# A change to a kernel

A Trainium2 kernel in Tile for eight cores. Each change is traced through the code before it is run; then its result is given, and at the end why.

## The inputs

From the reference program:

~~~python
kernel_name = 'mk_adj_preln_d2_adj_r2_7ee320'
~~~

The reference program's inputs, by name, type and shape, before any split over the cores:

~~~text
x: bfloat16 [8192, 128]
adj: bfloat16 [8192, 8192]
L0_gnn_W: bfloat16 [128, 128]
L0_gnn_b: bfloat16 [128]
L1_gnn_gcn_w: bfloat16 [128, 128]
L1_gnn_gcn_b: bfloat16 [128]
L1_gnn_ln_g: bfloat16 [128]
L1_gnn_ln_b: bfloat16 [128]
L1_gnn_w_in: bfloat16 [128, 512]
L1_gnn_conv_w: bfloat16 [256, 4]
L1_gnn_conv_b: bfloat16 [256]
L1_gnn_w_xp: bfloat16 [256, 40]
L1_gnn_w_dt: bfloat16 [8, 256]
L1_gnn_b_dt: bfloat16 [256]
L1_gnn_A_log: bfloat16 [256, 16]
L1_gnn_D_skip: bfloat16 [256]
L1_gnn_w_out: bfloat16 [256, 128]
~~~

## The kernel

This version passes the check below. Lines that stand in the diff are not repeated here, as marked.

~~~python
from collections import deque
import numpy as np
import concourse.bass as bass
import concourse.tile as tile
from concourse import mybir
from concourse.masks import make_identity
BF = mybir.dt.bfloat16
F32 = mybir.dt.float32
AF = mybir.ActivationFunctionType
ALU = mybir.AluOpType
PSUM = bass.MemoryType.PSUM
def input_shard_spec():
    return {}
def kernel(tc, ins, outs):
    nc = tc.nc
    V, S, G, T = nc.vector, nc.scalar, nc.gpsimd, nc.tensor
    x, adj, out = ins["x"], ins["adj"], outs[0]
    W0, b0 = ins["L0_gnn_W"], ins["L0_gnn_b"]
    gcn_w, gcn_b = ins["L1_gnn_gcn_w"], ins["L1_gnn_gcn_b"]
    ln_g, ln_b = ins["L1_gnn_ln_g"], ins["L1_gnn_ln_b"]
    w_in, conv_w, conv_b = ins["L1_gnn_w_in"], ins["L1_gnn_conv_w"], ins["L1_gnn_conv_b"]
    w_xp, w_dt, b_dt = ins["L1_gnn_w_xp"], ins["L1_gnn_w_dt"], ins["L1_gnn_b_dt"]
# ... lines 23 to 29 stand in the diff
    rv = [nc.dram_tensor(f"rv{b}", [4, 16, 8, 128], BF, kind="Internal") for b in range(8)]
    bcr = [nc.dram_tensor(f"bcr{b}", [32, 8, 128], BF, kind="Internal") for b in range(8)]
    oall = [nc.dram_tensor(f"oall{b}", [8, 128, 128], BF, kind="Internal") for b in range(8)]
    mask_c = nc.inline_tensor(np.array([[0.0]] + [[1.0]] * 7, np.float32))
    per = tc.alloc_tile_pool(name="per", bufs=1)
    big = tc.alloc_tile_pool(name="big", bufs=1)
    BB = 64 * 128 * 2
    adjT = [big.tile([128, 64, NB[w] * 128], BF, name=f"adjT{w}", offset=waves[w][0] * BB) for w in range(NW)]
    haloT = per.tile([128, 64, 24], BF, name="haloT")
    h2all = per.tile([128, 8, 1024], BF, name="h2all")
    x1 = per.tile([128, 8, 128], F32, name="x1")
    ident = per.tile([128, 128], BF, name="ident")
    identf = per.tile([128, 128], F32, name="identf")
    yr = [per.tile([128, 2, 128], BF, name=f"yr{b}") for b in range(8)]
    drecv = [y[0:8, :, :].rearrange("p h t -> p (h t)").bitcast(F32) for y in yr]
    epsc = per.tile([128, 2], F32, name="epsc")
    WT = per.tile([128, 128], BF, name="WT")
    gw = per.tile([128, 128], BF, name="gw")
    b0bc = per.tile([128, 128], BF, name="b0bc")
    Wk = per.tile([128, 4, 256], BF, name="Wk")
    wz = per.tile([128, 256], BF, name="wz")
    wxp = per.tile([128, 2, 40], BF, name="wxp")
    wbc = per.tile([128, 2, 32], BF, name="wbc")
    wdt = per.tile([8, 256], BF, name="wdt")
    wo = per.tile([128, 2, 128], BF, name="wo")
    vec = per.tile([128, 14], F32, name="vec")
    vb = per.tile([128, 9], BF, name="vb")
    Asc = per.tile([128, 4], F32, name="Asc")
    mask = per.tile([128, 1], F32, name="mask")
    selY = per.tile([128, 32], BF, name="selY")
    Cm = per.tile([128, 128], BF, name="Cm")
    J1 = per.tile([128, 128], BF, name="J1")
    dinv_own = per.tile([128, 8], F32, name="dinv_own")
    dinv = per.tile([128, 8, 8], F32, name="dinv")
    h3h = per.tile([128, 24], BF, name="h3h")
    SO = 7 * BB
    wnat = big.tile([128, 128], BF, name="wnat", offset=SO)
    wxc = big.tile([128, 256], BF, name="wxc", offset=SO + 256)
    cwb = big.tile([128, 1024], BF, name="cwb", offset=SO + 768)
    av = big.tile([128, 4], BF, name="av", offset=SO + 2816)
    ae = big.tile([128, 4], F32, name="ae", offset=SO + 2848)
    gb, gv, bv = vec[:, 0:1], vec[:, 1:2], vec[:, 2:3]
    cb, ncb, zb, nzb, bdt, Dk = vec[:, 3:5], vec[:, 5:7], vec[:, 7:9], vec[:, 9:11], vec[:, 11:13], vb[:, 5:7]
    hp = tc.alloc_tile_pool(name="hp", bufs=1)
    hall = hp.tile([128, 8, 1024], BF, name="hall")
    xo = hp.tile([128, 8, 128], BF, name="xo")
# ... lines 76 to 82 stand in the diff
        V.memset(epsc[:, 0:1], 1e-5)
        V.memset(epsc[:, 1:2], 1e-9)
        V.memset(J1[:], 1.0 / 128)
        def rstd(dst, src, eps):
            S.activation(dst, src, AF.Ln, bias=epsc[:, 0:1] if eps == 1e-5 else epsc[:, 1:2])
            S.activation(dst, dst, AF.Exp, scale=-0.5)
        lp = tc.alloc_tile_pool(name="ln0", bufs=1)
        xv = x[:, :].rearrange("(b c p) m -> c p b m", c=8, p=128)
        nc.sync.dma_start(out=xo[:], in_=xv[bass.ds(pid, 1)].rearrange("c p b m -> (c p) b m"))
        def layer0_norm():
            st = lp.tile([128, 8, 6], F32, name="st")
            mv = lp.tile([128, 8, 2], F32, name="mv")
            nb = lp.tile([128, 8], F32, name="nb")
            for b in range(8):
                V.bn_stats(out=st[:, b, :], in_=xo[:, b, :])
                V.bn_aggr(out=mv[:, b, :], in_=st[:, b, :])
            rstd(mv[:, :, 1], mv[:, :, 1], 1e-5)
            V.scalar_tensor_tensor(nb[:], mv[:, :, 0], -1.0, mv[:, :, 1], op0=ALU.mult, op1=ALU.mult)
            for b in range(8):
                S.activation(h0[:, b, :], xo[:, b, :], AF.Relu, bias=nb[:, b:b + 1], scale=mv[:, b, 1:2])
            inc = cc.remote_dma_broadcast_einops(hall[:], h0[:].rearrange("p b f -> p (b f)"),
# ... lines 104 to 110 stand in the diff
            q.dma_start(out=wxc[:], in_=w_in[:, 0:256])
            q.dma_start(out=wz[:], in_=w_in[:, 256:512])
            q.dma_start(out=gw[:], in_=gcn_w[:, :])
            q.dma_start(out=wxp[:], in_=w_xp[:, :].rearrange("(h p) c -> p h c", h=2))
# ... lines 115 to 121 stand in the diff
            q.dma_start(out=vb[:, 3:5], in_=conv_b[:].rearrange("(h p) -> p h", h=2))
            q.dma_start(out=vb[:, 5:7], in_=D_skip[:].rearrange("(h p) -> p h", h=2))
            q.dma_start(out=vb[:, 7:9], in_=b_dt[:].rearrange("(h p) -> p h", h=2))
# ... lines 125 to 133 stand in the diff
            cwv = cwb[:].rearrange("p (c k) -> p k c", k=4)
            for k in range(4):
                G.tensor_tensor(Wk[:, k, :], wxc[:], cwv[:, k, :], op=ALU.mult)
            for h in range(2):
                for w in range(2):
                    G.tensor_copy(wbc[:, h, :].rearrange("p (g w i) -> p w g i", g=4, w=2)[:, w, :, :],
                                  wxp[:, h, 8 + 16 * w:24 + 16 * w].rearrange("p (g i) -> p g i", g=4))
            G.tensor_tensor(Cm[:], ident[:], J1[:], op=ALU.subtract)
            idv = ident[:].rearrange("p (g d) -> p g d", g=4)
            G.tensor_add(selY[:], idv[:, 0, :], idv[:, 1, :])
            G.tensor_add(selY[:], selY[:], idv[:, 2, :])
            G.tensor_add(selY[:], selY[:], idv[:, 3, :])
            G.tensor_copy(vec[:, 0:3], vb[:, 0:3])
            G.tensor_copy(bdt, vb[:, 7:9])
            S.activation(ae[:], av[:], AF.Exp)
            G.tensor_scalar(Asc[:], ae[:], -1.0, 0.0, op0=ALU.mult, op1=ALU.add)
        def setup_bias(ps):
            lb = vb[:, 2:3]
            for h in range(2):
                for tap in range(4):
                    T.matmul(ps[:, h:h + 1], lhsT=Wk[:, tap, h * 128:(h + 1) * 128], rhs=lb, start=(tap == 0), stop=(tap == 3))
            for h in range(2):
                T.matmul(ps[:, 2 + h:3 + h], lhsT=wz[:, h * 128:(h + 1) * 128], rhs=lb, start=True, stop=True)
            V.tensor_tensor(cb, ps[:, 0:2], vb[:, 3:5], op=ALU.add)
            V.tensor_copy(zb, ps[:, 2:4])
            V.tensor_scalar(ncb, cb, -1.0, 0.0, op0=ALU.mult, op1=ALU.add)
            V.tensor_scalar(nzb, zb, -1.0, 0.0, op0=ALU.mult, op1=ALU.add)
        adv = adj[:, :].rearrange("(b c p) m -> c b p m", c=8, p=128)
        adh = adj[:, :].rearrange("(a q) m -> a q m", q=128)
        acc0 = tc.alloc_tile_pool(name="acc0", bufs=1, space=PSUM)
        a0 = acc0.tile([128, 8, 128], F32, name="a0")
        npool = tc.alloc_tile_pool(name="nat", bufs=5)
        sm = tc.alloc_tile_pool(name="sm", bufs=2)
        tps = tc.alloc_tile_pool(name="tp", bufs=2, space=PSUM)
        dps = tc.alloc_tile_pool(name="dps", bufs=2, space=PSUM)
        def hblk(c, b):
            return hall[:, c, b * 128:(b + 1) * 128]
        def arhs(q, b):
            w, j = wof[b]
            return adjT[w][:, q, j * 128:(j + 1) * 128]
        started = set()
        def mm0(s, ib):
            for c in range(8):
                bank = ib // 4
                first = bank not in started
                started.add(bank)
                T.matmul(a0[:, ib, :], lhsT=hblk(c, s), rhs=arhs(s * 8 + c, ib),
                         start=first, stop=(s == 7 and c == 7), skip_group_check=True)
        pend = deque()
        def drain(n):
            while pend and n > 0:
                mm0(*pend.popleft())
                n -= 1
        dps_t = {}
        dsums = {}
# ... lines 189 to 202 stand in the diff
            acc = dsums[b][:, kc:kc + 1]
            jk = x1[:].rearrange("p b f -> p (b f)").bitcast(BF)
            if kc == 3:
                V.tensor_scalar(jk[:, 0:512], nt[:, 0:512], 1.0, 0.0, op0=ALU.mult, op1=ALU.add, accum_out=dsums[b][:, 3:4])
                d2 = sm.tile([128, 1], F32, name="dp2")
                dsums[b, 2] = d2
# ... lines 209 to 230 stand in the diff
            dsend = sm.tile([1, 128], F32, name="dsend")
            V.tensor_copy(dsend[:], dr[0:1, 0:128])
            inc = cc.remote_dma_broadcast_einops(drecv[b], dsend[:], remote_sem=sems[1 + b],
                                                 repeat="R p c -> S (R p) c")
            cc.wait_inc(sems[1 + b], inc, acquire=[drecv[b]])
        def recv_d(b):
            dr = dps_t[b]
            T.transpose(dr[:, 128:136], drecv[b], identf[0:8, 0:8])
            V.tensor_copy(dinv[:, b, :], dr[:, 128:136])
            for c in range(8):
                V.tensor_scalar(hblk(c, b), hblk(c, b), dinv[:, b, c:c + 1], 0.0, op0=ALU.mult, op1=ALU.add)
            if b == 7:
                return
            for s in range(b + 1):
# ... lines 245 to 311 stand in the diff
                sl = slice(p * 256, p * 256 + 256)
# ... lines 313 to 377 stand in the diff
                for j in range(nb_):
# ... lines 379 to 393 stand in the diff
                                       op0=ALU.add, op1=ALU.mult)
            dbc = ps.tile([128, 2, 256], F32, name="dbc", tag="D")
            for h in range(2):
                T.matmul(dbc[0:8, 0, 0:n], lhsT=wxp[:, h, 0:8], rhs=u[:, h, 0:nb_, :], start=(h == 0), stop=(h == 1))
            for h in range(2):
                T.matmul(dbc[0:32, 1, 0:n], lhsT=wbc[:, h, :], rhs=u[:, h, 0:nb_, :], start=(h == 0), stop=(h == 1))
# ... lines 400 to 521 stand in the diff
    per.release()
~~~

## The check

Each version is built for the chip and then run in the instruction-level simulator with its race detector on. The run must end, and the outputs must be finite and agree with the reference within bounds. A version can fail by a data race, a semaphore race, a deadlock, NaN or inf, wrong values, a read of memory that it has not written, or a refusal by the build. The simulator fills memory that was never written with NaN and refuses most reads of bytes that still belong to an earlier tile. Tile gives a tile its slot at its first write; tiles of one tag take their slots in the order in which the code first writes them, while other ready work may be reordered; a deadlock over slots is found when the kernel is built. The race detector takes semaphore waits and drains, with what follows from them, as order. Queue order serves between TensorE's matmuls and transposes, except in the row-tile case below; on another engine it does not order a compute instruction's write after an earlier compute instruction's read, whatever the distance. It also counts as data races, when nothing orders them, two engines on one PSUM bank and 32-partition quadrant, reads included; two matmuls from different row tiles of one tiling mode into one bank and quadrant; and two Pool instructions in which different Q7 cores both read or both write the same 16 partitions, the cores being counted from each operand's start partition. A wait on an engine's compute instruction covers its earlier compute instructions. Most reads of SBUF or PSUM bytes last written under another tensor's name are refused, padding included.

## Change 1, to the kernel above

~~~diff
--- before.py
+++ after.py
@@ -23,7 +23,7 @@
     A_log, D_skip, w_out = ins["L1_gnn_A_log"], ins["L1_gnn_D_skip"], ins["L1_gnn_w_out"]
     S.preload_act_table_set("natural_log_exp_and_others")
     pid = nc.sync.partition_id()
-    waves = [[0], [1, 2], [3, 4], [5, 6], [7]]
+    waves = [[0], [1], [2, 3], [4, 5], [6, 7]]
     NW = len(waves)
     wof = {b: (w, j) for w, bl in enumerate(waves) for j, b in enumerate(bl)}
     NB = [len(bl) for bl in waves]
@@ -76,7 +76,7 @@
     h0 = hp.tile([128, 8, 128], BF, name="h0")
     shared = [hall[:], h2all[:]] + [y[:] for y in yr]
     shared += [t[:, :, :, :] for t in rv] + [t[:, :, :] for t in bcr] + [t[:, :, :] for t in oall]
-    with tc.collective(replica_groups=[list(range(8))], shared_outs=shared, sems=13 + 4 * 8) as cc:
+    with tc.collective(replica_groups=[list(range(8))], shared_outs=shared, sems=13 + 4 * 8) as cc, tc.manual_schedule():
         sems = list(cc.sems)
         make_identity(nc, ident[:])
         make_identity(nc, identf[:])
@@ -104,7 +104,7 @@
                                                  remote_sem=sems[0], repeat="R p c -> S p R c")
             cc.wait_inc(sems[0], inc, acquire=[hall[:]])
         def load_weights():
-            q = nc.sync
+            q = nc.gpsimd
             q.dma_start(out=wnat[:], in_=W0[:, :])
             q.dma_start(out=b0bc[:], in_=b0[:].unsqueeze(0).to_broadcast([128, 128]))
             q.dma_start(out=cwb[:], in_=conv_w[:, :].rearrange("c k -> (c k)").unsqueeze(0).to_broadcast([128, 1024]))
@@ -115,7 +115,7 @@
             q.dma_start(out=wdt[:], in_=w_dt[:, :])
             q.dma_start(out=wo[:], in_=w_out[:, :].rearrange("(h p) c -> p h c", h=2))
         def load_vecs():
-            q = nc.sync
+            q = nc.gpsimd
             q.dma_start(out=vb[:, 0:1], in_=gcn_b[:].unsqueeze(1))
             q.dma_start(out=vb[:, 1:2], in_=ln_g[:].unsqueeze(1))
             q.dma_start(out=vb[:, 2:3], in_=ln_b[:].unsqueeze(1))
@@ -125,9 +125,9 @@
             Av = A_log[:, :].rearrange("(h s p) (g i) -> s h g p i", h=2, s=8, g=4)
             for g in range(4):
                 for h in range(2):
-                    q.dma_start(out=av[g * 32 + h * 16:g * 32 + h * 16 + 16, :],
+                    nc.sync.dma_start(out=av[g * 32 + h * 16:g * 32 + h * 16 + 16, :],
                                 in_=Av[bass.ds(pid, 1), h, g, :, :].rearrange("s p i -> (s p) i"))
-            q.dma_start(out=mask[:], in_=mask_c[bass.ds(pid, 1), :].to_broadcast([128, 1]))
+            nc.sync.dma_start(out=mask[:], in_=mask_c[bass.ds(pid, 1), :].to_broadcast([128, 1]))
         def setup_compute(ps):
             T.transpose(ps[:, 0:64].bitcast(BF), wnat[:], ident[:])
             V.tensor_copy(WT[:], ps[:, 0:64].bitcast(BF))
@@ -189,14 +189,14 @@
         def load(b, kc):
             nt = npool.tile([128, 2048], BF, name="nt")
             cs = slice(kc * 2048, kc * 2048 + 2048)
-            if b < 8:
-                nc.sync.dma_start(out=nt[:], in_=adv[bass.ds(pid, 1), b, :, cs].rearrange("a p m -> (a p) m"))
-            else:
-                nc.sync.dma_start(out=nt[0:3, :], in_=adh[bass.ds((pid + 63) % 64, 1), 125:128, cs].rearrange("a p m -> (a p) m"))
-                for bb in range(1, 8):
-                    nc.sync.dma_start(out=nt[3 * bb:3 * bb + 3, :],
-                                      in_=adh[bass.ds(pid + 8 * bb - 1, 1), 125:128, cs].rearrange("a p m -> (a p) m"))
+            nc.sync.dma_start(out=nt[:], in_=adv[bass.ds(pid, 1), b, :, cs].rearrange("a p m -> (a p) m"))
             return nt
+        hnat = big.tile([24, 8192], BF, name="hnat", offset=6 * BB)
+        def load_halo():
+            nc.sync.dma_start(out=hnat[0:3, :], in_=adh[bass.ds((pid + 63) % 64, 1), 125:128, :].rearrange("a p m -> (a p) m"))
+            for bb in range(1, 8):
+                nc.sync.dma_start(out=hnat[3 * bb:3 * bb + 3, :],
+                                  in_=adh[bass.ds(pid + 8 * bb - 1, 1), 125:128, :].rearrange("a p m -> (a p) m"))
         def degree(b, kc, nt):
             if kc == 0:
                 dsums[b] = sm.tile([128, 4], F32, name="dp")
@@ -209,22 +209,28 @@
                 S.activation(jk[:, 512:2048], nt[:, 512:2048], AF.Copy, accum_out=d2[:])
             else:
                 S.activation(jk, nt[:], AF.Copy, accum_out=acc)
+        pts = {}
         def transp(b, kc, nt):
+            pt = tps.tile([128, 16, 128], BF, name="pt")
+            pts[b, kc] = pt
             rows = 128 if b < 8 else 24
-            pt = tps.tile([128, 16, 128], BF, name="pt")
             for c in range(16):
-                T.transpose(pt[:, c, 0:rows], nt[0:rows, c * 128:(c + 1) * 128], ident[0:rows, 0:rows])
+                o = c * 128 + (kc * 2048 if b == 8 else 0)
+                T.transpose(pt[:, c, 0:rows], nt[0:rows, o:o + 128], ident[0:rows, 0:rows])
+        def evac(b, kc):
+            pt = pts.pop((b, kc))
             qs = slice(kc * 16, kc * 16 + 16)
             if b < 8:
                 w, j = wof[b]
                 V.tensor_copy(adjT[w][:, qs, j * 128:(j + 1) * 128], pt[:])
             else:
                 V.tensor_copy(haloT[:, qs, :], pt[:, :, 0:24])
-        def send_d(b):
+        def sum_d(b):
             dsum = sm.tile([128, 1], F32, name="dsum")
             V.tensor_reduce(out=dsum[:], in_=dsums[b][:], op=ALU.add, axis=mybir.AxisListType.X)
             V.tensor_tensor(dsum[:], dsum[:], dsums[b, 2][:], op=ALU.add)
             rstd(dinv_own[:, b:b + 1], dsum[:], 1e-9)
+        def send_d(b):
             dr = dps.tile([128, 136], F32, name="dr")
             dps_t[b] = dr
             T.matmul(dr[0:1, 0:128], lhsT=dinv_own[:, b:b + 1], rhs=identf[:], start=True, stop=True)
@@ -245,67 +251,70 @@
                 pend.append((s, b))
             for ib in range(b):
                 pend.append((b, ib))
-        seq = [(b, kc) for b in (0, 8, 1, 2, 3, 4, 5, 6, 7) for kc in range(4)]
         nts = {}
-        li = 0
-        def load_next():
-            nonlocal li
-            if li < len(seq):
-                if seq[li][0] == 8:
-                    for kc in range(4):
-                        nts[seq[li]] = load(*seq[li])
-                        li += 1
-                        break
-                else:
-                    nts[seq[li]] = load(*seq[li])
-                    li += 1
-        for _ in range(4):
-            load_next()
+        order = [(b, kc) for b in range(8) for kc in range(4)]
+        nload = 0
+        def load_upto(n):
+            nonlocal nload
+            while nload < min(n, 32):
+                nts[order[nload]] = load(*order[nload])
+                nload += 1
         layer0_norm()
+        load_upto(4)
+        load_halo()
         load_weights()
-        for (b, kc) in seq:
-            while (b, kc) not in nts:
-                load_next()
+        for t, (b, kc) in enumerate(order):
+            load_upto(t + 1)
             nt = nts.pop((b, kc))
+            if kc == 0 and b > 0:
+                sum_d(b - 1)
+            degree(b, kc, nt)
             transp(b, kc, nt)
-            if b < 8:
-                degree(b, kc, nt)
-            if b == 1 and kc == 0:
+            if kc == 0 and b > 0:
+                send_d(b - 1)
+            evac(b, kc)
+            load_upto(t + 5)
+            if t == 3:
                 load_vecs()
-            prev = {1: 0}.get(b, b - 1) if 1 <= b < 8 else None
-            if b == 2 and kc == 0:
+                for k2 in range(4):
+                    transp(8, k2, hnat)
+                    evac(8, k2)
+            if b == 2 and kc == 3:
                 setup_compute(dps.tile([128, 136], F32, name="dr"))
-            if b == 3 and kc == 0:
+            if b == 3 and kc == 3:
                 setup_bias(dps.tile([128, 136], F32, name="dr"))
-            if prev is not None:
-                if kc == 0:
-                    send_d(prev)
-                if kc == 2:
-                    recv_d(prev)
-            drain((len(pend) + 3) // 4 if kc >= 2 else (len(pend) + 1) // 2)
+            if kc == 2 and b > 0:
+                recv_d(b - 1)
+            left = {0: 2, 1: 1, 2: 4, 3: 3}[kc]
+            drain((len(pend) + left - 1) // left)
+        sum_d(7)
+        while len(pend) > 4:
+            drain(1)
         send_d(7)
         drain(100)
         for s in range(7):
             mm0(s, 7)
         recv_d(7)
-        tps_done = tps
-        ep = sm
         st = lp.tile([128, 8, 6], F32, name="st1")
         mv = lp.tile([128, 8, 2], F32, name="mv1")
         nb = lp.tile([128, 8], F32, name="nb1")
         h2 = h0
-        def epi(b):
-            s0 = ep.tile([128, 128], BF, name="s0")
-            S.activation(s0[:], a0[:, b, :], AF.Copy)
+        s0s = {}
+        def epi_a(b):
+            s0s[b] = sm.tile([128, 128], BF, name="s0")
+            S.activation(s0s[b][:], a0[:, b, :], AF.Copy)
+        def epi_b(b):
             po = dps.tile([128, 136], F32, name="dr")
-            T.matmul(po[:, 0:128], lhsT=s0[:], rhs=WT[:], start=True, stop=True)
-            tmp = ep.tile([128, 128], F32, name="tmp")
+            T.matmul(po[:, 0:128], lhsT=s0s[b][:], rhs=WT[:], start=True, stop=True)
+            tmp = sm.tile([128, 128], F32, name="tmp")
             V.scalar_tensor_tensor(tmp[:], po[:, 0:128], dinv_own[:, b:b + 1], b0bc[:], op0=ALU.mult, op1=ALU.add)
             V.scalar_tensor_tensor(x1[:, b, :], tmp[:], 0.0, xo[:, b, :], op0=ALU.max, op1=ALU.add)
             V.bn_stats(out=st[:, b, :], in_=x1[:, b, :])
             V.bn_aggr(out=mv[:, b, :], in_=st[:, b, :])
+        def epi_c(b):
             rstd(mv[:, b, 1:2], mv[:, b, 1:2], 1e-5)
             V.scalar_tensor_tensor(nb[:, b:b + 1], mv[:, b, 0:1], -1.0, mv[:, b, 1:2], op0=ALU.mult, op1=ALU.mult)
+        def epi_d(b):
             S.activation(h2[:, b, :], x1[:, b, :], AF.Relu, bias=nb[:, b:b + 1], scale=mv[:, b, 1:2])
             if b % 2 == 1:
                 p = b // 2
@@ -313,65 +322,68 @@
                 inc = cc.remote_dma_broadcast_einops(h2all[:, :, sl], h2[:, b - 1:b + 1, :].rearrange("p b f -> p (b f)"),
                                                      remote_sem=sems[9 + p], repeat="R p c -> S p R c")
                 cc.wait_inc(sems[9 + p], inc, acquire=[h2all[:, :, sl]])
-        for ib in range(8):
-            mm0(7, ib)
-            if ib >= 1:
-                epi(ib - 1)
-        epi(7)
+        for t in range(11):
+            if t < 8:
+                mm0(7, t)
+                epi_a(t)
+            if 0 <= t - 1 < 8:
+                epi_b(t - 1)
+            if 0 <= t - 2 < 8:
+                epi_c(t - 2)
+            if 0 <= t - 3 < 8:
+                epi_d(t - 3)
         for pool in (dps, tps, sm, npool, acc0, lp, hp):
             pool.release()
         fr = tc.alloc_tile_pool(name="fr", bufs=1)
         keep = tc.alloc_tile_pool(name="keep", bufs=1)
         sc = tc.alloc_tile_pool(name="sc", bufs=2)
         ps = tc.alloc_tile_pool(name="ps1", bufs=1, space=PSUM)
-        def norm_front(a1ap, n, out_h3):
-            s1 = fr.tile([128, 256], BF, name="s1")
-            S.activation(s1[:, 0:n], a1ap, AF.Copy)
-            hps = ps.tile([128, 256], F32, name="hps", tag="H", bufs=2)
-            T.matmul(hps[:, 0:n], lhsT=gw[:], rhs=s1[:, 0:n], start=True, stop=True)
-            hr = fr.tile([128, 256], BF, name="hr")
-            S.activation(hr[:, 0:n], hps[:, 0:n], AF.Relu, bias=gb)
-            yield
-            cen = ps.tile([128, 256], F32, name="cen", tag="H", bufs=2)
-            T.matmul(cen[:, 0:n], lhsT=Cm[:], rhs=hr[:, 0:n], start=True, stop=True)
-            sq = fr.tile([128, 256], BF, name="sq")
-            S.activation(sq[:, 0:n], cen[:, 0:n], AF.Square)
-            var = ps.tile([128, 256], F32, name="var", tag="H", bufs=2)
-            T.matmul(var[:, 0:n], lhsT=J1[:], rhs=sq[:, 0:n], start=True, stop=True)
-            rs = fr.tile([128, 256], F32, name="rs")
-            rstd(rs[:, 0:n], var[:, 0:n], 1e-5)
-            yield
-            V.scalar_tensor_tensor(out_h3, cen[:, 0:n], gv, rs[:, 0:n], op0=ALU.mult, op1=ALU.mult)
-        def halo_front():
-            a1 = ps.tile([128, 2, 128], F32, name="a1")
+        uD, sz = {}, {}
+        def front(w):
+            bl, nb_ = waves[w], NB[w]
+            n = nb_ * 128
+            m = n + 24 if w == 0 else n
+            a1 = ps.tile([128, 256], F32, name="a1")
             for q in range(64):
                 b, c = q // 8, q % 8
-                T.matmul(a1[:, 0, 0:24], lhsT=h2all[:, c, b * 128:(b + 1) * 128], rhs=haloT[:, q, :],
+                T.matmul(a1[:, 0:n], lhsT=h2all[:, c, b * 128:(b + 1) * 128], rhs=adjT[w][:, q, :],
                          start=(q == 0), stop=(q == 63))
-            hf = fr.tile([128, 24], F32, name="hf")
-            for _ in norm_front(a1[:, 0, 0:24], 24, hf[:]):
-                pass
-            V.tensor_scalar(hf[:, 0:3], hf[:, 0:3], bv, mask[:, 0:1], op0=ALU.add, op1=ALU.mult)
-            V.tensor_scalar(hf[:, 0:3], hf[:, 0:3], bv, 0.0, op0=ALU.subtract, op1=ALU.add)
-            V.tensor_copy(h3h[:], hf[:])
-        uD, sz, us = {}, {}, {}
-        def front(w):
-            nb_ = NB[w]
-            n = nb_ * 128
-            a1 = ps.tile([128, 2, 128], F32, name="a1")
-            a1f = a1[:].rearrange("p b t -> p (b t)")
-            for q in range(64):
-                b, c = q // 8, q % 8
-                T.matmul(a1f[:, 0:n], lhsT=h2all[:, c, b * 128:(b + 1) * 128], rhs=adjT[w][:, q, :],
-                         start=(q == 0), stop=(q == 63))
-                if q % 32 == 31:
+                if q == 31:
                     yield
+            if w == 0:
+                a1h = ps.tile([128, 256], F32, name="a1h", tag="H", bufs=2)
+                for q in range(64):
+                    b, c = q // 8, q % 8
+                    T.matmul(a1h[:, 0:24], lhsT=h2all[:, c, b * 128:(b + 1) * 128], rhs=haloT[:, q, :],
+                             start=(q == 0), stop=(q == 63))
+            yield
+            s1 = fr.tile([128, 256], BF, name="s1")
+            S.activation(s1[:, 0:n], a1[:, 0:n], AF.Copy)
+            if w == 0:
+                S.activation(s1[:, n:m], a1h[:, 0:24], AF.Copy)
+            hps = ps.tile([128, 256], F32, name="hps", tag="H", bufs=2)
+            T.matmul(hps[:, 0:m], lhsT=gw[:], rhs=s1[:, 0:m], start=True, stop=True)
+            hr = fr.tile([128, 256], BF, name="hr")
+            S.activation(hr[:, 0:m], hps[:, 0:m], AF.Relu, bias=gb)
+            cen = ps.tile([128, 256], F32, name="cen", tag="H", bufs=2)
+            T.matmul(cen[:, 0:m], lhsT=Cm[:], rhs=hr[:, 0:m], start=True, stop=True)
+            sq = fr.tile([128, 256], BF, name="sq")
+            S.activation(sq[:, 0:m], cen[:, 0:m], AF.Square)
+            var = ps.tile([128, 256], F32, name="var", tag="H", bufs=2)
+            T.matmul(var[:, 0:m], lhsT=J1[:], rhs=sq[:, 0:m], start=True, stop=True)
+            rs = fr.tile([128, 256], F32, name="rs")
+            rstd(rs[:, 0:m], var[:, 0:m], 1e-5)
+            yield
             h3 = fr.tile([128, 2, 131], BF, name="h3")
-            for j, b in enumerate(waves[w]):
-                G.tensor_copy(h3[:, j, 0:3], h3h[:, b * 3:b * 3 + 3])
-            gen = norm_front(a1f[:, 0:n], n, h3[:, 0:nb_, 3:131])
-            for _ in gen:
-                yield
+            if w == 0:
+                hf = fr.tile([128, 24], F32, name="hf")
+                V.scalar_tensor_tensor(hf[:], cen[:, n:m], gv, rs[:, n:m], op0=ALU.mult, op1=ALU.mult)
+                V.tensor_scalar(hf[:, 0:3], hf[:, 0:3], bv, mask[:, 0:1], op0=ALU.add, op1=ALU.mult)
+                V.tensor_scalar(hf[:, 0:3], hf[:, 0:3], bv, 0.0, op0=ALU.subtract, op1=ALU.add)
+                V.tensor_copy(h3h[:], hf[:])
+            V.scalar_tensor_tensor(h3[:, 0:nb_, 3:131], cen[:, 0:n].rearrange("p (j t) -> p j t", t=128), gv,
+                                   rs[:, 0:n].rearrange("p (j t) -> p j t", t=128), op0=ALU.mult, op1=ALU.mult)
+            V.tensor_copy(h3[:, 0:nb_, 0:3], h3h[:, bl[0] * 3:bl[0] * 3 + nb_ * 3].rearrange("p (j r) -> p j r", r=3))
             xc = ps.tile([128, 2, 2, 128], F32, name="xc")
             zp = ps.tile([128, 2, 2, 128], F32, name="zp")
             for h in range(2):
@@ -379,15 +391,15 @@
                     for tap in range(4):
                         T.matmul(xc[:, h, j, :], lhsT=Wk[:, tap, h * 128:(h + 1) * 128], rhs=h3[:, j, tap:tap + 128],
                                  start=(tap == 0), stop=(tap == 3))
-            for h in range(2):
-                T.matmul(zp[:, h, 0:nb_, :], lhsT=wz[:, h * 128:(h + 1) * 128], rhs=h3[:, 0:nb_, 3:131], start=True, stop=True)
             e1 = fr.tile([128, 2, 2, 128], F32, name="e1")
             e1v = e1[:, :, 0:nb_, :]
             for h in range(2):
                 S.activation(e1[:, h, 0:nb_, :], xc[:, h, 0:nb_, :], AF.Exp, scale=-1.0, bias=ncb[:, h:h + 1])
-            yield
             S.activation(e1v, e1v, AF.Ln, bias=1.0)
             S.activation(e1v, e1v, AF.Exp, scale=-1.0)
+            for h in range(2):
+                T.matmul(zp[:, h, 0:nb_, :], lhsT=wz[:, h * 128:(h + 1) * 128], rhs=h3[:, 0:nb_, 3:131], start=True, stop=True)
+            yield
             u = fr.tile([128, 2, 2, 128], BF, name="u")
             for h in range(2):
                 V.scalar_tensor_tensor(u[:, h, 0:nb_, :], xc[:, h, 0:nb_, :], cb[:, h:h + 1], e1[:, h, 0:nb_, :],
@@ -400,122 +412,151 @@
             dtr = fr.tile([8, 256], BF, name="dtr")
             S.activation(dtr[:, 0:n], dbc[0:8, 0, 0:n], AF.Copy)
             bcs = fr.tile([32, 2, 128], BF, name="bcs")
-            V.tensor_copy(bcs[:, 0:nb_, :], dbc[0:32, 1, 0:n].rearrange("p (j t) -> p j t", t=128))
-            for j, b in enumerate(waves[w]):
+            S.activation(bcs[:, 0:nb_, :], dbc[0:32, 1, 0:n].rearrange("p (j t) -> p j t", t=128), AF.Copy)
+            for j, b in enumerate(bl):
                 sm_ = sems[14 + 4 * b]
                 inc = cc.remote_dma_broadcast_einops(bcr[b][:, :, :], bcs[:, j, :], remote_sem=sm_, repeat="R p t -> S p R t")
                 cc.wait_inc(sm_, inc, acquire=[bcr[b][:, :, :]])
-            yield
             dtp = ps.tile([128, 2, 256], F32, name="dtp", tag="D")
             for h in range(2):
                 T.matmul(dtp[:, h, 0:n], lhsT=wdt[:, h * 128:(h + 1) * 128], rhs=dtr[:, 0:n], start=True, stop=True)
             ab = fr.tile([128, 2, 256], F32, name="ab")
-            rl = fr.tile([128, 2, 256], F32, name="rl")
+            rl = fr.tile([128, 2, 256], F32, name="rl", tag="e1")
             for h in range(2):
                 S.activation(ab[:, h, 0:n], dtp[:, h, 0:n], AF.Abs, bias=bdt[:, h:h + 1])
             S.activation(ab[:, :, 0:n], ab[:, :, 0:n], AF.Exp, scale=-1.0)
-            for h in range(2):
-                V.tensor_scalar(rl[:, h, 0:n], dtp[:, h, 0:n], bdt[:, h:h + 1], 0.0, op0=ALU.add, op1=ALU.max)
             S.activation(ab[:, :, 0:n], ab[:, :, 0:n], AF.Ln, bias=1.0)
             yield
+            for h in range(2):
+                V.tensor_scalar(rl[:, h, 0:n], dtp[:, h, 0:n], bdt[:, h:h + 1], 0.0, op0=ALU.add, op1=ALU.max)
             dtw = fr.tile([128, 4, 2, 128], BF, name="dtw")
             V.tensor_tensor(dtw[:, 0:2, 0:nb_, :], ab[:, :, 0:n].rearrange("p h (j t) -> p h j t", t=128),
                             rl[:, :, 0:n].rearrange("p h (j t) -> p h j t", t=128), op=ALU.add)
             V.tensor_tensor(dtw[:, 2:4, 0:nb_, :], dtw[:, 0:2, 0:nb_, :], u[:, :, 0:nb_, :], op=ALU.mult)
-            for j, b in enumerate(waves[w]):
+            for j, b in enumerate(bl):
                 sm_ = sems[13 + 4 * b]
                 inc = cc.remote_dma_broadcast_einops(rv[b][:, :, :, :], dtw[:, :, j, :], remote_sem=sm_,
                                                      rearrange="R (S p) q t -> S q p R t", sizes=dict(p=16))
                 cc.wait_inc(sm_, inc, acquire=[rv[b][:, :, :, :]])
+            e2 = fr.tile([128, 2, 2, 128], F32, name="e2", tag="e1")
+            e2v = e2[:, :, 0:nb_, :]
+            for h in range(2):
+                S.activation(e2[:, h, 0:nb_, :], zp[:, h, 0:nb_, :], AF.Exp, scale=-1.0, bias=nzb[:, h:h + 1])
+            S.activation(e2v, e2v, AF.Ln, bias=1.0)
+            S.activation(e2v, e2v, AF.Exp, scale=-1.0)
             yield
             uD[w] = keep.tile([128, 2, nb_, 128], BF, name=f"uD{w}")
             sz[w] = keep.tile([128, 2, nb_, 128], BF, name=f"sz{w}")
             for h in range(2):
-                G.tensor_tensor(uD[w][:, h, :, :], u[:, h, 0:nb_, :], Dk[:, h:h + 1].unsqueeze(2).to_broadcast([128, nb_, 128]), op=ALU.mult)
-            e2 = fr.tile([128, 2, 2, 128], F32, name="e2", tag="e1")
-            e2v = e2[:, :, 0:nb_, :]
-            for h in range(2):
-                S.activation(e2[:, h, 0:nb_, :], zp[:, h, 0:nb_, :], AF.Exp, scale=-1.0, bias=nzb[:, h:h + 1])
-            S.activation(e2v, e2v, AF.Ln, bias=1.0)
-            S.activation(e2v, e2v, AF.Exp, scale=-1.0)
-            for h in range(2):
                 V.scalar_tensor_tensor(sz[w][:, h, :, :], zp[:, h, 0:nb_, :], zb[:, h:h + 1], e2[:, h, 0:nb_, :],
                                        op0=ALU.add, op1=ALU.mult)
-        hprev = [None] * 4
-        def scan(w):
-            nb_ = NB[w]
-            for j, b in enumerate(waves[w]):
-                rvv = rv[b][:, :, :, :].rearrange("(x h) p r t -> (h p) x (r t)", x=2)
-                bcv = bcr[b][:, :, :].rearrange("(g w i) r t -> g w i (r t)", w=2, g=4)
+            for h in range(2):
+                G.tensor_tensor(uD[w][:, h, :, :], u[:, h, 0:nb_, :], Dk[:, h:h + 1].unsqueeze(2).to_broadcast([128, nb_, 128]), op=ALU.mult)
+            yield
+        hst = {}
+        blk = {}
+        def scan_load(b):
+            rvv = rv[b][:, :, :, :].rearrange("(x h) p r t -> (h p) x (r t)", x=2)
+            bcv = bcr[b][:, :, :].rearrange("(g w i) r t -> g w i (r t)", w=2, g=4)
+            dwt = sc.tile([128, 2, 1024], BF, name="dwt")
+            BC = big.tile([128, 2, 4, 1024], BF, name=f"BC{b}", offset=(b % 2) * 2 * BB)
+            for wq in range(2):
+                for g in range(4):
+                    nc.sync.dma_start(out=BC[g * 32:g * 32 + 32, wq, :, :],
+                                      in_=bcv[g, wq].unsqueeze(0).to_broadcast([32, 4, 1024]))
+                if wq == 0:
+                    for g in range(4):
+                        nc.sync.dma_start(out=dwt[g * 32:g * 32 + 32, :, :], in_=rvv)
+            blk[b] = (dwt, BC)
+        ats, hcs, bbs = {}, {}, {}
+        def step_exp(n):
+            b, i = n // 4, n % 4
+            ats[n] = big.tile([128, 1024], F32, name=f"a{n}", offset=BB + (n % 2) * 4096)
+            S.activation(ats[n][:], blk[b][0][:, 0, :], AF.Exp, scale=Asc[:, i:i + 1])
+        def on_pool(n):
+            return n % 5 in (1, 3)
+        def step_bb(n, eng):
+            b, i = n // 4, n % 4
+            bbs[n] = sc.tile([128, 1024], BF, name="bb")
+            eng.tensor_tensor(bbs[n][:], blk[b][0][:, 1, :], blk[b][1][:, 0, i, :], op=ALU.mult)
+        def step_scan(n):
+            b, i = n // 4, n % 4
+            if n not in bbs:
+                step_bb(n, V)
+            if b % 2 == 0:
+                h_ = sc.tile([128, 1024], BF, name=f"h{i}", bufs=1)
+            else:
+                h_ = big.tile([128, 1024], BF, name=f"hb{n}", offset=BB + 8192 + i * 2048)
+            init = 0.0 if b == 0 else hst[n - 4][:, 1023:1024]
+            V.tensor_tensor_scan(h_[:], ats[n][:], bbs[n][:], init, op0=ALU.mult, op1=ALU.add)
+            hst[n] = h_
+            hcs[n] = sc.tile([128, 1024], BF, name="hc")
+            G.tensor_tensor(hcs[n][:], h_[:], blk[b][1][:, 1, i, :], op=ALU.mult)
+        yps = {}
+        def step_y(n):
+            b, i = n // 4, n % 4
+            if i == 0:
+                yps[b] = ps.tile([32, 2, 512], F32, name="yp")
+            yp = yps[b]
+            for q in range(2):
+                T.matmul(yp[:, q, :], lhsT=selY[:], rhs=hcs[n][:, q * 512:(q + 1) * 512], start=(i == 0), stop=(i == 3))
+            if i == 3:
                 ysb = sc.tile([32, 8, 128], BF, name="ysb", bufs=1)
-                dwt = sc.tile([128, 2, 1024], BF, name="dwt")
-                dtt, wt = dwt[:, 0, :], dwt[:, 1, :]
-                BC = big.tile([128, 2, 4, 1024], BF, name=f"BC{b}", offset=(b % 2) * BB)
-                for g in range(4):
-                    nc.sync.dma_start(out=dwt[g * 32:g * 32 + 32, :, :], in_=rvv)
-                for wq in range(2):
-                    for g in range(4):
-                        nc.sync.dma_start(out=BC[g * 32:g * 32 + 32, wq, :, :],
-                                          in_=bcv[g, wq].unsqueeze(0).to_broadcast([32, 4, 1024]))
-                yp = ps.tile([32, 2, 512], F32, name="yp")
-                for i in range(4):
-                    a = big.tile([128, 1024], F32, name=f"a{b}_{i}", offset=2 * BB + (i % 2) * 4096)
-                    S.activation(a[:], dtt, AF.Exp, scale=Asc[:, i:i + 1])
-                    bb = sc.tile([128, 1024], BF, name="bb", bufs=1)
-                    V.tensor_tensor(bb[:], wt, BC[:, 0, i, :], op=ALU.mult)
-                    if b % 2 == 0:
-                        h_ = sc.tile([128, 1024], BF, name=f"h{i}", bufs=1)
-                    else:
-                        h_ = big.tile([128, 1024], BF, name=f"hb{b}_{i}", offset=2 * BB + 8192 + i * 2048)
-                    init = 0.0 if hprev[i] is None else hprev[i][:, 1023:1024]
-                    V.tensor_tensor_scan(h_[:], a[:], bb[:], init, op0=ALU.mult, op1=ALU.add)
-                    hprev[i] = h_
-                    hc = sc.tile([128, 1024], BF, name="hc")
-                    G.tensor_tensor(hc[:], h_[:], BC[:, 1, i, :], op=ALU.mult)
-                    for q in range(2):
-                        T.matmul(yp[:, q, :], lhsT=selY[:], rhs=hc[:, q * 512:(q + 1) * 512],
-                                 start=(i == 0), stop=(i == 3))
-                    if i == 3:
-                        S.activation(ysb[:].rearrange("p r t -> p (r t)"),
-                                     yp[:].rearrange("p q t -> p (q t)"), AF.Copy)
-                        sm_ = sems[15 + 4 * b]
-                        inc = cc.remote_dma_broadcast_einops(yr[b][:], ysb[:], remote_sem=sm_,
-                                                             rearrange="R (h p) S t -> S (R p) h t", sizes=dict(h=2))
-                        cc.wait_inc(sm_, inc, acquire=[yr[b][:]])
-                    yield
-        def tail(w):
-            nb_ = NB[w]
-            for j, b in enumerate(waves[w]):
-                gt = fr.tile([128, 2, 128], BF, name="gt")
-                V.tensor_tensor(gt[:], yr[b][:], uD[w][:, :, j, :], op=ALU.add)
-                V.tensor_tensor(gt[:], gt[:], sz[w][:, :, j, :], op=ALU.mult)
-                op_ = ps.tile([128, 128], F32, name="op", tag="D")
-                for h in range(2):
-                    T.matmul(op_[:], lhsT=gt[:, h, :], rhs=wo[:, h, :], start=(h == 0), stop=(h == 1))
-                ob = fr.tile([128, 128], BF, name="ob")
-                V.tensor_tensor(ob[:], op_[:], x1[:, b, :], op=ALU.add)
-                sm_ = sems[16 + 4 * b]
-                inc = cc.remote_dma_broadcast_einops(oall[b][:, :, :], ob[:], remote_sem=sm_, repeat="R p f -> S R p f")
-                cc.wait_inc(sm_, inc, acquire=[oall[b][:, :, :]])
-                nc.sync.dma_start(out=out[b * 1024:(b + 1) * 1024, :].rearrange("(p r) f -> p (r f)", p=128),
-                                  in_=oall[b][:, :, :].rearrange("r p c -> (r p c)").rearrange("(q z) -> q z", q=128))
-        def run(gen):
-            for _ in gen:
-                pass
-        halo_front()
-        run(front(0))
-        run(front(1))
-        for w in range(NW):
-            nxt = front(w + 2) if w + 2 < NW else None
-            for n, _ in enumerate(scan(w)):
-                if n == 1 and w >= 1:
-                    tail(w - 1)
-                if nxt is not None:
-                    for _ in range(2 if NB[w] == 1 else 1):
-                        next(nxt, None)
-            if nxt is not None:
-                run(nxt)
-        tail(NW - 1)
+                S.activation(ysb[:].rearrange("p r t -> p (r t)"), yp[:].rearrange("p q t -> p (q t)"), AF.Copy)
+                sm_ = sems[15 + 4 * b]
+                inc = cc.remote_dma_broadcast_einops(yr[b][:], ysb[:], remote_sem=sm_,
+                                                     rearrange="R (h p) S t -> S (R p) h t", sizes=dict(h=2))
+                cc.wait_inc(sm_, inc, acquire=[yr[b][:]])
+        def tail(b):
+            w, j = wof[b]
+            gt = fr.tile([128, 2, 128], BF, name="gt")
+            V.tensor_tensor(gt[:], yr[b][:], uD[w][:, :, j, :], op=ALU.add)
+            V.tensor_tensor(gt[:], gt[:], sz[w][:, :, j, :], op=ALU.mult)
+            op_ = ps.tile([128, 128], F32, name="op", tag="D")
+            for h in range(2):
+                T.matmul(op_[:], lhsT=gt[:, h, :], rhs=wo[:, h, :], start=(h == 0), stop=(h == 1))
+            ob = fr.tile([128, 128], BF, name="ob")
+            V.tensor_tensor(ob[:], op_[:], x1[:, b, :], op=ALU.add)
+            sm_ = sems[16 + 4 * b]
+            inc = cc.remote_dma_broadcast_einops(oall[b][:, :, :], ob[:], remote_sem=sm_, repeat="R p f -> S R p f")
+            cc.wait_inc(sm_, inc, acquire=[oall[b][:, :, :]])
+        def store(b):
+            nc.sync.dma_start(out=out[b * 1024:(b + 1) * 1024, :].rearrange("(p r) f -> p (r f)", p=128),
+                              in_=oall[b][:, :, :].rearrange("r p c -> (r p c)").rearrange("(q z) -> q z", q=128))
+        fronts = [front(w) for w in range(NW)]
+        def stages(*ws):
+            for w in ws:
+                next(fronts[w], None)
+        stages(0, 0, 0, 0, 0)
+        stages(1)
+        stages(0)
+        stages(1)
+        stages(0, 1)
+        scan_load(0)
+        stages(2, 1)
+        todo = deque([(2, 1), (1,), (1, 2), (2,), (2,), (2,), (2,)] + [(3,)] * 7 + [(4,)] * 7)
+        step_exp(0)
+        for n in range(32):
+            b, i = n // 4, n % 4
+            if i == 1 and b + 1 < 8:
+                scan_load(b + 1)
+            if i == 1 and b >= 2:
+                store(b - 2)
+            step_scan(n)
+            if n + 1 < 32:
+                step_exp(n + 1)
+                if on_pool(n + 1):
+                    step_bb(n + 1, G)
+            if n >= 1:
+                step_y(n - 1)
+            if todo:
+                stages(*todo.popleft())
+            if i == 3 and b >= 1:
+                tail(b - 1)
+        step_y(31)
+        store(6)
+        tail(7)
+        store(7)
         for pool in (ps, sc, keep, fr):
             pool.release()
     big.release()
~~~

### Trace

1. The hunks in order.
   - `waves` is regrouped, so adjT0 sits at 0, adjT1 at BB, adjT2 at 2BB, adjT3 at 4BB, adjT4 at 6BB..8BB.
   - `tc.manual_schedule()` is added to the context.
   - Weight and vector loads move to the gpsimd queue; the `av` and `mask` loads stay on sync.
   - The halo is loaded whole into `hnat` (big pool, 6BB).
   - `transp` is split from `evac`, and `send_d` from `sum_d`.
   - The layer-0 loop is reordered.
   - The epilogue becomes four skewed stages.
   - `front` is rewritten with the halo folded into w=0 and new yields.
   - `rl` shares tag "e1" and moves below a yield.
   - `scan` becomes `scan_load`, `step_exp`, `step_bb`, `step_scan`, `step_y`; `BC`, `a`, `hb` get new offsets.
   - `tail` and `store` are separate and per block; a `todo` list interleaves the stages.

2. Big-pool overlaps. BB = 16384 bytes. `hnat` is 8192 bf16 = 16384 bytes at 6BB, and its reads come at t == 3. adjT4 is first written by `evac(6, 0)`, t = 24. The setup tiles at 7BB are read in `setup_compute` at b = 2, kc = 3, also before t = 24. No later access to the old tiles is printed, so this closes.

3. Scan-side overlaps. `BC` takes 2·4·1024·2 = 16384 bytes at 0 (even b) or 2BB (odd b). `a` uses BB..BB+8192 and `hb` uses BB+8192..2BB. BC0 covers adjT0, read in front(0) stages 1-2. a0 covers adjT1, whose 64 matmuls are issued by the second `next` of front(1), before `step_exp(0)`. BC1 covers adjT2: its matmuls end in stage 2 of front(2), at n = 0, and `scan_load(1)` comes at n = 1. The offsets close.

4. Layer-0 slots. `nt` has 5 slots; after tile t is used, `load_upto(t + 5)` reaches index t+4, leaving four live. `pt` has 2 slots and is evacuated in the same trip. "dr" has 2: `send_d(b-1)` at kc 0, `recv_d(b-1)` at kc 2, setup at kc 3. "dp" has 2, with `sum_d(b-1)` ahead of `degree(b, 0)`. s0 has 2, with `epi_b` one trip later. Nothing is held across a later need.

5. PSUM in the second phase: "H" 2 banks, a1 1, xc 1, zp 1, "D" 1 (2·256·4 = 2048 bytes), yp 2 (4096 bytes). The sum is 8, the number of banks the Trainium skill gives. So "D" has exactly one slot, shared by `dbc`, `dtp` and `op_`.

6. Stages of `front`, counted by yields: 1 at q == 31; 2 after the halo matmuls; 3 after `rstd`; 4 after zp; 5 after `ab` Ln; 6 after e2; 7 after uD. Stage 5 writes `dbc`, sends `bcr`, writes `dtp` and reads it with Abs. Stage 6 starts with `V.tensor_scalar(rl[:, h, 0:n], dtp[:, h, 0:n], ...)` and then sends `rv`. So `dtp` stays live across yield 5.

7. `todo` by trip: n=0 (2,1), n=1 (1), n=2 (1,2), n=3..6 (2), n=7..13 (3), n=14..20 (4). Front 0 has had 5+1+1 = 7 calls before `scan_load(0)`, so rv0 is sent. Front 1 has four calls before the loop and the fifth at n = 0.

8. Is rv1 sent before `scan_load(1)`? That call stands at the top of n = 1 (`if i == 1 and b + 1 < 8`). Front 1 has then run 5 stages; the send of rv1 is stage 6, run by `stages(*todo.popleft())` at the end of n = 1. The DMAs `dwt[g * 32:..] <- rvv` therefore precede, in code, both the send and its `cc.wait_inc(sm_, inc, acquire=[rv[b]...])`. bcr1 is sent in stage 5, so the `BC` part is in order. The same holds for rv2: `scan_load(2)` at n = 5 finds front 2 after calls at pre-loop, n=0, 2, 3, 4 = 5. Nothing printed orders those reads after the peers' writes. At run time that gives unwritten bytes or a race with the remote write. This is a real fault, met only if the build finishes.

9. Does any tag hold a slot past a later request? "D" across `tail`: `tail(b - 1)` is called at i == 3, after the stage call. n = 7: front 3 is at stage 1, so "D" is free for tail(0). n = 11: the stage call is front 3's fifth (7, 8, 9, 10, 11), which leaves `dtp` written with `rl` not yet issued. Then `tail(1)` writes `op_` with tag "D". The slot is free only after `rl` reads `dtp`, which is issued in stage 6 at n = 12.

10. Following that on the queues. TensorE: the `op_` matmul waits for the release of `dtp`. VectorE in code order: the two gt operations, then `V.tensor_tensor(ob[:], op_[:], x1...)`, which waits for the `op_` matmul; then at n = 12 `step_scan(12)`, and then `rl`. The skill gives the VectorE queue as strict FIFO. So `op_` waits for `rl`, `rl` stands behind `ob`, and `ob` waits for `op_`. With code order kept, as the name `manual_schedule` suggests, this is a closed cycle. A free scheduler could put `rl` first; the page for that context is not printed, and the lines that enter it suggest that code order now rules.

11. Other crossings of "D". n = 15: front 4 is at stage 2, free. n = 19: front 4 is at stage 6, `rl` has been issued, free. Front 2's stage 5 is at n = 4 and stage 6 at n = 5, with no tail between. Front 1's stage 5 at n = 0 and stage 6 at n = 1 also have none. Only n = 11 closes the cycle.

12. Other tags. "e1": e1 is last read by u in stage 5, `rl` is first written in stage 6, and e2 comes after dtw; no crossing. "H" in w = 0 runs a1h, hps, cen, var, each old tile read before the next request. `dwt` and `bb` have 2 slots with old readers issued earlier. `h` alternates between sc and big, and hst[n-4] is read before its bytes are reused.

13. Weighing. Two faults have one root: a stage boundary lies before `rl` and the `rv` send, one call too late for the `todo` table. The slot cycle on "D" at n = 11 is met while building, ahead of any simulated read. The early read of rv1 and rv2 is the runner-up; it would show as unwritten data, NaN or a race if instructions may be moved past `op_`. The forecast is a deadlock over the single "D" slot, found at build.

Verdict before the run: it deadlocks (chance of passing: 4 in 100).

### Result

The version deadlocked.

~~~text
concourse.bass_interp.DeadlockException: Deadlock detected!
Tile op_2710 (needed by I-2711, InstMatmult from kernel.py::517) is waiting for a slot of tag 'D' of pool 'ps1' (bufs=1); all of that tag's slots are held by dtp_2698.
If the tiles on a line above must be live at the same time, raise bufs= for their tag or give some of them another tag.
Core 0, ins I-2712, InstMatmult from kernel.py::517 deadlocked waiting for instruction I-2711, InstMatmult from kernel.py::517 to start in instruction I-2712
Core 0, ins I-2714, InstTensorTensor from kernel.py::519 deadlocked waiting for instruction I-2712, InstMatmult from kernel.py::517 to complete in instruction I-2714
Core 0, ins I-2715, InstRemoteDMABroadcastHostgenTriggerAnt from kernel.py::521 deadlocked waiting for instruction I-2714, InstTensorTensor from kernel.py::519 to complete in instruction I-2715
Core 0, ins I-2716, InstRemoteWaitInc from kernel.py::522 deadlocked waiting for instruction I-2715, InstRemoteDMABroadcastHostgenTriggerAnt from kernel.py::521 to complete in instruction I-2716
Core 0, ins I-2718, InstTensorTensor from kernel.py::481 deadlocked waiting for instruction I-2714, InstTensorTensor from kernel.py::519 to start in instruction I-2718
Core 0, ins I-2720, InstTensorScalarPtr from kernel.py::491 deadlocked waiting for instruction I-2718, InstTensorTensor from kernel.py::481 to complete in instruction I-2720
Core 0, ins I-2722, InstTensorTensor from kernel.py::494 deadlocked waiting for instruction I-2720, InstTensorScalarPtr from kernel.py::491 to complete in instruction I-2722
Core 0, ins I-2722, InstTensorTensor from kernel.py::494 deadlocked waiting for instruction I-2716, InstRemoteWaitInc from kernel.py::522 to start in instruction I-2722
Core 0, ins I-2726, InstTensorTensor from kernel.py::481 deadlocked waiting for instruction I-2718, InstTensorTensor from kernel.py::481 to start in instruction I-2726
Core 0, ins I-2726, InstTensorTens
~~~

## Trying a fix

Steps 9 and 10 found this fault: op_2710 is tail(1)'s op_, dtp_2698 is front 3's dtp, and I-2714 at line 519 is ob. The printed message is cut off. The boundary before rl also causes step 8's early reads of rv1 and rv2; moving it mends both.

~~~diff
--- before.py
+++ after.py
@@ -427,5 +427,4 @@
             S.activation(ab[:, :, 0:n], ab[:, :, 0:n], AF.Exp, scale=-1.0)
             S.activation(ab[:, :, 0:n], ab[:, :, 0:n], AF.Ln, bias=1.0)
-            yield
             for h in range(2):
                 V.tensor_scalar(rl[:, h, 0:n], dtp[:, h, 0:n], bdt[:, h:h + 1], 0.0, op0=ALU.add, op1=ALU.max)
@@ -439,4 +438,5 @@
                                                      rearrange="R (S p) q t -> S q p R t", sizes=dict(p=16))
                 cc.wait_inc(sm_, inc, acquire=[rv[b][:, :, :, :]])
+            yield
             e2 = fr.tile([128, 2, 2, 128], F32, name="e2", tag="e1")
             e2v = e2[:, :, 0:nb_, :]
~~~

Stage 5 now ends after rl has read dtp and rv is announced, so tail(1) finds "D" free. Front 1 announces rv1 at n = 0, before scan_load(1); front 2 announces rv2 at n = 4, before scan_load(2). The count stays at seven stages and no tile grows. Tag "e1" still passes from e1 to rl to e2. The remaining risk is a race or wrong value elsewhere in this large rewrite, which the build deadlock hid. Chance of passing: 84 in 100.

The patched version passed the check.

The run confirms that the slot cycle is gone and that nothing it hid fails the check; it moved one `yield` past both `rl` and the `rv` send, so the two were not tried apart, and it was not run on a chip. The patch cures the fault. It gives up the boundary between the `ab` work and `rl`, so stage 5 is longer and stage 6 shorter. A second call of the same front in `todo` at n = 0, 4 and 11 would be another place; it was not run.

## Why change 1 failed

The rule is that a slot's next tile cannot be written until the readers of the old one have run, and that in a queue kept in code order no such reader may stand behind work that needs the next tile. It comes from the message and the slot count of "D". Before the change `rl` was issued in the stage that wrote `dtp`, so no `tail` could fall between them.

For `rv` the rule is that, of this core's reads and writes of the acquired buffer, only those that come after `cc.wait_inc` in the code wait for its count. Formerly `front(w)` was finished before `scan(w)` began.

On a chip. The build stops while the instructions are being ordered, so no program exists and nothing reaches a chip.

The trace in hindsight. Steps 9 and 10 decided it, and recounted they hold. Step 10 inferred from the name that `manual_schedule` keeps code order; the message bears it out, with I-2718 waiting on I-2714 to start.

Step 8's second fault, `scan_load(1)` and `scan_load(2)` ahead of the `rv` sends, was never run, since the build stopped first. The patched version does not have it: stage 5 now contains the send, and fronts 1 and 2 reach that stage at n = 0 and n = 4, one trip before the loads.

To carry over. When stages split by yields are interleaved with other code that asks for a one-slot tag, list for each yield the tiles of that tag still unread, and see whether another tile of the tag is written before the reader, whose place in queue order may depend on it.
